# First attention stage: when scores may use the third PSUM bank, tensor-engine issue order within a step, and the split of denominator tiles

A Trainium2 kernel in raw Bass, reviewed for correctness before it was run.

## The reference

~~~python
import numpy as np
import jax
import jax.numpy as jnp
def _softmax(x, axis=-1):
    return jax.nn.softmax(x, axis=axis)
def _gelu(x):
    return jax.nn.gelu(x, approximate=True)
def _silu(x):
    return jax.nn.silu(x)
def _sigmoid(x):
    return jax.nn.sigmoid(x)
def _layernorm(x, axis=-1, eps=1e-05):
    m = jnp.mean(x, axis=axis, keepdims=True)
    v = jnp.var(x, axis=axis, keepdims=True)
    return (x - m) / jnp.sqrt(v + eps)
def _scatter_add(tgt, idx, src, axis=0):
    return tgt.at[idx].add(src)
def _segment_sum(src, seg, n):
    return jax.ops.segment_sum(src, seg, n)
kernel_name = 'mk_xattn_ffn_d2_seqx_r4_0936c1'
def setup_inputs(seed: int=0):
    np.random.seed(seed)
    _w = jnp.asarray
    def _rec_inputs():
        import jax
        import jax.numpy as jnp
        _rk = jax.random.key(seed)
        x = -0.0003929 + 0.9999 * jax.random.normal(jax.random.fold_in(_rk, 1), (4, 512, 512), jnp.float32)
        _lenS = 512 - jax.random.randint(jax.random.fold_in(_rk, 7), (4,), 0, max(1, 512 // 4) + 1, jnp.int32)
        _lenS2 = 1601 - jax.random.randint(jax.random.fold_in(_rk, 8), (4,), 0, max(1, 1601 // 4) + 1, jnp.int32)
        _ctx_2048P = jax.random.normal(jax.random.fold_in(_rk, 11), (4, 16, 512), jnp.float32)
        _ctx_2048c = jax.random.dirichlet(jax.random.fold_in(_rk, 511), 0.3 * jnp.ones((16,), jnp.float32), (4, 1601))
        _ctx_2048t = jnp.einsum('bsk,bkd->bsd', _ctx_2048c, _ctx_2048P)
        _ctx_2048t = _ctx_2048t * jax.lax.rsqrt(jnp.mean(jnp.square(_ctx_2048t)) + 1e-12) * 0.953939
        ctx_2048 = -0.000514642 + 1.00011 * (_ctx_2048t + 0.3 * jax.random.normal(jax.random.fold_in(_rk, 611), (4, 1601, 512), jnp.float32))
        _validS = jnp.arange(512)[None, :] < _lenS[:, None]
        _validS2 = jnp.arange(1601)[None, :] < _lenS2[:, None]
        _causal = jnp.tril(jnp.ones((512, 512), dtype=bool))
        mask_BxS2_ik0 = jnp.where(jnp.broadcast_to(_validS2[:, :], (4, 1601)), 0, 1).astype(jnp.int32)
        return (x, ctx_2048, mask_BxS2_ik0)
    x, ctx_2048, mask_BxS2_ik0 = _rec_inputs()
    def _L0_xattn_setup():
        import jax, jax.numpy as jnp
        import numpy as np
        NUM_HEADS = 16
        def _qdq(x):
            s = jnp.maximum(jnp.max(jnp.abs(x), axis=-1, keepdims=True) / 127.0, 1e-08)
            return jnp.clip(jnp.round(x / s), -127.0, 127.0) * s
        key = jax.random.key(seed)
        ks = jax.random.split(key, 8)
        B, N, M, D = (2, 1024, 128, 512)
        w_std = 0.02
        return {'x': jax.random.normal(ks[0], (B, N, D), jnp.float32), 'cond': jax.random.normal(ks[1], (B, M, D), jnp.float32), 'wq': jax.random.normal(ks[2], (D, D), jnp.float32) * w_std, 'bq': jax.random.normal(ks[3], (D,), jnp.float32) * w_std, 'wkv': jax.random.normal(ks[4], (2 * D, D), jnp.float32) * w_std, 'bkv': jax.random.normal(ks[5], (2 * D,), jnp.float32) * w_std, 'wp': jax.random.normal(ks[6], (D, D), jnp.float32) * w_std, 'bp': jax.random.normal(ks[7], (D,), jnp.float32) * w_std}
    _L0_xattn_all = _L0_xattn_setup()
    _L0_xattn_in = {k: v for k, v in _L0_xattn_all.items() if k in ('wq', 'bq', 'wkv', 'bkv', 'wp', 'bp')}
    del _L0_xattn_all
    def _L0_ffn_setup():
        import jax, jax.numpy as jnp
        import numpy as np
        D_MODEL = 512
        D_FF = 2048
        BATCH = 4
        SEQ = 512
        MAX_EXP = 4
        NUM_BITS = 8
        C_CHUNKS = 2
        SCALE = 0.1
        def _pow2_ternary(key, out_dim, in_dim, max_exp):
            k1, k2 = jax.random.split(key)
            t = jax.random.randint(k1, (out_dim, in_dim), -1, 2).astype(jnp.float32)
            e = jax.random.randint(k2, (out_dim, in_dim), 0, max_exp + 1).astype(jnp.float32)
            return t * jnp.exp2(-e)
        def _lookup_act(h):
            total_bits = NUM_BITS * C_CHUNKS
            qmax = 2 ** (total_bits - 1) - 1
            qmin = -2 ** (total_bits - 1)
            q = jnp.clip(jnp.round(h / SCALE), qmin, qmax)
            return jax.nn.gelu(q * SCALE)
        key = jax.random.key(seed)
        kx, k1, k2 = jax.random.split(key, 3)
        x = jax.random.normal(kx, (BATCH, SEQ, D_MODEL), dtype=jnp.float32)
        W1 = _pow2_ternary(k1, D_FF, D_MODEL, MAX_EXP)
        W2 = _pow2_ternary(k2, D_MODEL, D_FF, MAX_EXP)
        return {'x': x, 'W1': W1, 'W2': W2}
    _L0_ffn_all = _L0_ffn_setup()
    _L0_ffn_in = {k: v for k, v in _L0_ffn_all.items() if k in ('W1', 'W2')}
    del _L0_ffn_all
    def _L1_xattn_setup():
        import jax, jax.numpy as jnp
        import numpy as np
        import math
        H = 512
        NH = 16
        HD = H // NH
        EPS_LN = 1e-05
        RES_SCALE_MAX = 0.3
        def _nan_clean(x, lim=10000.0):
            return jnp.nan_to_num(x, nan=0.0, posinf=lim, neginf=-lim)
        key = jax.random.key(seed)
        ks = jax.random.split(key, 12)
        B, S, T = (4, 512, 64)
        std = 1.0 / math.sqrt(H)
        return {'hidden_states': jax.random.normal(ks[0], (B, S, H), jnp.float32), 'audio_tokens': jax.random.normal(ks[1], (B, T, H), jnp.float32), 'attention_mask': jax.random.randint(ks[2], (B, T), 0, 2, jnp.int32), 'Wq': jax.random.normal(ks[3], (H, H), jnp.float32) * std, 'bq': jnp.zeros((H,), jnp.float32), 'Wk': jax.random.normal(ks[4], (H, H), jnp.float32) * std, 'bk': jnp.zeros((H,), jnp.float32), 'Wv': jax.random.normal(ks[5], (H, H), jnp.float32) * std, 'bv': jnp.zeros((H,), jnp.float32), 'Wo': jax.random.normal(ks[6], (H, H), jnp.float32) * std, 'bo': jnp.zeros((H,), jnp.float32), 'ln_gamma': jnp.ones((H,), jnp.float32), 'ln_beta': jnp.zeros((H,), jnp.float32), 'residual_scale': jnp.float32(0.05)}
    _L1_xattn_all = _L1_xattn_setup()
    _L1_xattn_in = {k: v for k, v in _L1_xattn_all.items() if k in ('Wq', 'bq', 'Wk', 'bk', 'Wv', 'bv', 'Wo', 'bo', 'ln_gamma', 'ln_beta', 'residual_scale')}
    del _L1_xattn_all
    def _L1_ffn_setup():
        import jax, jax.numpy as jnp
        import numpy as np
        DIM = 512
        N_EXPERTS = 8
        TOP_K = 2
        key = jax.random.key(seed)
        ks = jax.random.split(key, 5)
        x = jax.random.normal(ks[0], (4, 1024, DIM), dtype=jnp.float32)
        W_up = jax.random.normal(ks[1], (DIM, DIM), dtype=jnp.float32) * (1.0 / np.sqrt(DIM))
        W_down = jax.random.normal(ks[2], (DIM, DIM), dtype=jnp.float32) * (1.0 / np.sqrt(DIM))
        W_gate = jax.random.normal(ks[3], (N_EXPERTS, DIM), dtype=jnp.float32) * (1.0 / np.sqrt(DIM))
        W_expert = jax.random.normal(ks[4], (DIM, DIM), dtype=jnp.float32) * (1.0 / np.sqrt(DIM))
        return {'x': x, 'W_up': W_up, 'W_down': W_down, 'W_gate': W_gate, 'W_expert': W_expert}
    _L1_ffn_all = _L1_ffn_setup()
    _L1_ffn_in = {k: v for k, v in _L1_ffn_all.items() if k in ('W_up', 'W_down', 'W_gate', 'W_expert')}
    del _L1_ffn_all
    return {'x': x, 'ctx_2048': ctx_2048, 'mask_BxS2_ik0': mask_BxS2_ik0, 'L0_xattn_wq': _L0_xattn_in['wq'], 'L0_xattn_bq': _L0_xattn_in['bq'], 'L0_xattn_wkv': _L0_xattn_in['wkv'], 'L0_xattn_bkv': _L0_xattn_in['bkv'], 'L0_xattn_wp': _L0_xattn_in['wp'], 'L0_xattn_bp': _L0_xattn_in['bp'], 'L0_ffn_W1': _L0_ffn_in['W1'], 'L0_ffn_W2': _L0_ffn_in['W2'], 'L1_xattn_Wq': _L1_xattn_in['Wq'], 'L1_xattn_bq': _L1_xattn_in['bq'], 'L1_xattn_Wk': _L1_xattn_in['Wk'], 'L1_xattn_bk': _L1_xattn_in['bk'], 'L1_xattn_Wv': _L1_xattn_in['Wv'], 'L1_xattn_bv': _L1_xattn_in['bv'], 'L1_xattn_Wo': _L1_xattn_in['Wo'], 'L1_xattn_bo': _L1_xattn_in['bo'], 'L1_xattn_ln_gamma': _L1_xattn_in['ln_gamma'], 'L1_xattn_ln_beta': _L1_xattn_in['ln_beta'], 'L1_xattn_residual_scale': _L1_xattn_in['residual_scale'], 'L1_ffn_W_up': _L1_ffn_in['W_up'], 'L1_ffn_W_down': _L1_ffn_in['W_down'], 'L1_ffn_W_gate': _L1_ffn_in['W_gate'], 'L1_ffn_W_expert': _L1_ffn_in['W_expert']}
def reference(x, ctx_2048, mask_BxS2_ik0, L0_xattn_wq, L0_xattn_bq, L0_xattn_wkv, L0_xattn_bkv, L0_xattn_wp, L0_xattn_bp, L0_ffn_W1, L0_ffn_W2, L1_xattn_Wq, L1_xattn_bq, L1_xattn_Wk, L1_xattn_bk, L1_xattn_Wv, L1_xattn_bv, L1_xattn_Wo, L1_xattn_bo, L1_xattn_ln_gamma, L1_xattn_ln_beta, L1_xattn_residual_scale, L1_ffn_W_up, L1_ffn_W_down, L1_ffn_W_gate, L1_ffn_W_expert):
    import jax
    import jax.numpy as jnp
    def _L0_xattn_ref(x, cond, wq, bq, wkv, bkv, wp, bp):
        import jax, jax.numpy as jnp
        import numpy as np
        NUM_HEADS = 16
        def _qdq(x):
            s = jnp.maximum(jnp.max(jnp.abs(x), axis=-1, keepdims=True) / 127.0, 1e-08)
            return jnp.clip(jnp.round(x / s), -127.0, 127.0) * s
        B, N, C = x.shape
        M = cond.shape[1]
        H = NUM_HEADS
        Dh = C // H
        q = _qdq(x) @ _qdq(wq).T + bq
        kv = cond @ wkv.T + bkv
        k, v = jnp.split(kv, 2, axis=-1)
        q = q.reshape(B, N, H, Dh)
        k = k.reshape(B, M, H, Dh)
        v = v.reshape(B, M, H, Dh)
        scale = 1.0 / np.sqrt(Dh)
        attn = jax.nn.softmax(jnp.einsum('bnhd,bmhd->bhnm', q, k) * scale, axis=-1)
        o = jnp.einsum('bhnm,bmhd->bnhd', attn, v).reshape(B, N, C)
        out = _qdq(o) @ _qdq(wp).T + bp
        return out
    def _L0_ffn_ref(x, W1, W2):
        import jax, jax.numpy as jnp
        import numpy as np
        D_MODEL = 512
        D_FF = 2048
        BATCH = 4
        SEQ = 512
        MAX_EXP = 4
        NUM_BITS = 8
        C_CHUNKS = 2
        SCALE = 0.1
        def _pow2_ternary(key, out_dim, in_dim, max_exp):
            k1, k2 = jax.random.split(key)
            t = jax.random.randint(k1, (out_dim, in_dim), -1, 2).astype(jnp.float32)
            e = jax.random.randint(k2, (out_dim, in_dim), 0, max_exp + 1).astype(jnp.float32)
            return t * jnp.exp2(-e)
        def _lookup_act(h):
            total_bits = NUM_BITS * C_CHUNKS
            qmax = 2 ** (total_bits - 1) - 1
            qmin = -2 ** (total_bits - 1)
            q = jnp.clip(jnp.round(h / SCALE), qmin, qmax)
            return jax.nn.gelu(q * SCALE)
        h = jnp.einsum('bsd,fd->bsf', x, W1)
        a = _lookup_act(h)
        return jnp.einsum('bsf,df->bsd', a, W2)
    def _L1_xattn_ref(hidden_states, audio_tokens, attention_mask, Wq, bq, Wk, bk, Wv, bv, Wo, bo, ln_gamma, ln_beta, residual_scale):
        import jax, jax.numpy as jnp
        import numpy as np
        import math
        H = 512
        NH = 16
        HD = H // NH
        EPS_LN = 1e-05
        RES_SCALE_MAX = 0.3
        def _nan_clean(x, lim=10000.0):
            return jnp.nan_to_num(x, nan=0.0, posinf=lim, neginf=-lim)
        B, S, _ = hidden_states.shape
        T = audio_tokens.shape[1]
        hs = _nan_clean(hidden_states).astype(jnp.float32)
        at = _nan_clean(audio_tokens).astype(jnp.float32)
        def proj(x, W, b, L):
            y = x @ W.T + b
            return y.reshape(B, L, NH, HD).transpose(0, 2, 1, 3)
        q = _nan_clean(proj(hs, Wq, bq, S))
        k = _nan_clean(proj(at, Wk, bk, T))
        v = _nan_clean(proj(at, Wv, bv, T))
        scale = max(math.sqrt(HD), 1e-08)
        scores = jnp.einsum('bhsd,bhtd->bhst', q, k) / scale
        scores = jnp.clip(scores, -50.0, 50.0)
        scores = jnp.nan_to_num(scores, nan=0.0, posinf=50.0, neginf=-50.0)
        attend = (attention_mask.astype(jnp.float32) > 0.5)[:, None, None, :]
        scores = jnp.where(attend, scores, -10000.0)
        scores = jnp.clip(scores, -50.0, 50.0)
        probs = jax.nn.softmax(scores, axis=-1)
        probs = jnp.nan_to_num(probs, nan=0.0, posinf=1.0, neginf=0.0)
        probs = probs / (probs.sum(axis=-1, keepdims=True) + 1e-08)
        ctx = jnp.einsum('bhst,bhtd->bhsd', probs, v)
        ctx = ctx.transpose(0, 2, 1, 3).reshape(B, S, H)
        delta = _nan_clean(ctx @ Wo.T + bo)
        rs = jnp.clip(residual_scale, 0.0, RES_SCALE_MAX)
        delta = rs * delta
        mu = delta.mean(axis=-1, keepdims=True)
        var = jnp.mean((delta - mu) ** 2, axis=-1, keepdims=True)
        delta = (delta - mu) / jnp.sqrt(var + EPS_LN) * ln_gamma + ln_beta
        return delta
    def _L1_ffn_ref(x, W_up, W_down, W_gate, W_expert):
        import jax, jax.numpy as jnp
        import numpy as np
        DIM = 512
        N_EXPERTS = 8
        TOP_K = 2
        logits = jnp.einsum('bsd,ed->bse', x, W_gate)
        routing_weights, selected_experts = jax.lax.top_k(logits, TOP_K)
        shared_out = jnp.einsum('bsd,od->bso', jax.nn.relu(jnp.einsum('bsd,od->bso', x, W_up)), W_down)
        rw = jax.nn.softmax(routing_weights, axis=-1)
        expert_out = jnp.einsum('bsd,do->bso', x, W_expert)
        moe_out = jnp.sum(rw, axis=-1, keepdims=True) * expert_out
        return shared_out + moe_out
    x = x + _L0_xattn_ref(_layernorm(x, axis=-1), ctx_2048, L0_xattn_wq, L0_xattn_bq, L0_xattn_wkv, L0_xattn_bkv, L0_xattn_wp, L0_xattn_bp)
    x = x + _L0_ffn_ref(_layernorm(x, axis=-1), L0_ffn_W1, L0_ffn_W2)
    x = x + _L1_xattn_ref(_layernorm(x, axis=-1), ctx_2048, mask_BxS2_ik0, L1_xattn_Wq, L1_xattn_bq, L1_xattn_Wk, L1_xattn_bk, L1_xattn_Wv, L1_xattn_bv, L1_xattn_Wo, L1_xattn_bo, L1_xattn_ln_gamma, L1_xattn_ln_beta, L1_xattn_residual_scale)
    x = x + _L1_ffn_ref(_layernorm(x, axis=-1), L1_ffn_W_up, L1_ffn_W_down, L1_ffn_W_gate, L1_ffn_W_expert)
    return x
_drawn_inputs = setup_inputs
def setup_inputs(seed=0):
    import zlib
    import numpy as np
    out = dict(_drawn_inputs(seed))
    spreads = {'L1_xattn_bq': (0.0, 2.0),
     'L1_xattn_bk': (0.0, 2.0),
     'L1_xattn_bv': (0.0, 2.0),
     'L1_xattn_bo': (0.0, 2.0),
     'L1_xattn_ln_gamma': (1.0, 0.6),
     'L1_xattn_ln_beta': (0.0, 2.0)}
    factors = {'L0_xattn_wq': 7.094,
     'L0_xattn_bq': 64.0,
     'L0_xattn_bkv': 5.631,
     'L0_xattn_bp': 2.737,
     'L1_xattn_Wq': 64.0,
     'L1_xattn_Wk': 64.0,
     'L1_xattn_Wv': 39.428,
     'L1_xattn_Wo': 36.935,
     'L1_ffn_W_up': 8.0,
     'L1_ffn_W_down': 8.0,
     'L1_ffn_W_gate': 64.0,
     'L1_ffn_W_expert': 7.388}
    for name, (base, spread) in spreads.items():
        noise = np.random.default_rng([zlib.crc32(name.encode()), seed]).standard_normal(out[name].shape)
        drawn = base * np.exp(spread * noise) if base else spread * noise
        out[name] = jnp.asarray(drawn.astype(out[name].dtype))
    for name, factor in factors.items():
        out[name] = (out[name] * factor).astype(out[name].dtype)
    return out
~~~

## The kernel before

This version passed the check below.

Parts that the change does not touch are left out, as marked.

~~~python
import math
from contextlib import ExitStack
from itertools import chain
import concourse.bass as bass
from concourse import mybir
F32 = mybir.dt.float32
F32R = mybir.dt.float32r
BF16 = mybir.dt.bfloat16
I32 = mybir.dt.int32
ALU = mybir.AluOpType
ACT = mybir.ActivationFunctionType
AX = mybir.AxisListType
P = 128
B, S, D, T, H, FF, NE = 4, 512, 512, 1601, 16, 2048, 8
DH = D // H
KT = D // P
RT = S // P
HPG = P // DH
NG = H // HPG
UNITS = B * NG
TT = -(-T // P)
TP = T + T % 2
TROWS = [min(P, T - P * i) for i in range(TT)]
KCH = [(0, 402), (402, 400), (802, 400), (1202, 400)]
MCH, MW, MV = [0, 400, 800, 1200], 402, 401
FT = FF // P
SUMS = NG * HPG * S // P
MAGIC = 12582912.0
ROOT = float(DH) ** 0.5
EPS = 1e-5
# ... lines 31 to 101 left out
def build(nc, a, out):
    with ExitStack() as stack:
        V, A, M, G, Y = nc.vector, nc.scalar, nc.tensor, nc.gpsimd, nc.sync
        psum = stack.enter_context(nc.psum_tensor("psum", [P, 8, 512], F32))
        bank = lambda i: psum[:, i, :]
        def allocator(scope, side=None):
            return lambda name, shape, dt=F32: scope.enter_context(nc.sbuf_tensor(name, shape, dt, side=side))
        def same_place(sbuf, first, second):
            with ExitStack() as brief:
                one = allocator(brief)(*first)
            two = sbuf(*second)
            return one, two
        constant = allocator(stack)
        ident = constant("ident", [P, P])
        minus_half = constant("minus_half", [P, RT])
        def scratch(name, shape, dt=F32):
            return nc.dram_tensor(name, shape, dt).ap()
# ... lines 119 to 133 left out
        def opened(stage):
            mine, held = [], ExitStack()
            def sem(name):
                mine.append(held.enter_context(nc.semaphore(f"{stage}_{name}")))
# ... lines 138 to 239 left out
        G_done = stack.enter_context(nc.semaphore("ident_zeroed"))
# ... lines 241 to 293 left out
        def kv_and_q_projection(context, rows, next_k, next_q, win_max):
            with ExitStack() as scope:
                sbuf = allocator(scope)
                sem, close = opened("a")
                TILES = 2 * (NG * len(KCH) + TT)
                WP = 3
# ... lines 300 to 303 left out
                NV = 3
# ... lines 305 to 338 left out
                FIRST_JOB, JOB_TICKS, LATE = 18, 4, 10
# ... lines 340 to 354 left out
                MAXIMA_AT, ONE_WINDOW, EARLIER, IN_PAIRS = 25, 11, 6, (14, 17, 20, 23, 26)
# ... lines 356 to 389 left out
                def pe_program():
# ... lines 391 to 401 left out
                    def maxima():
# ... lines 403 to 406 left out
                        for i in range(HPG * RT * 2):
# ... lines 408 to 418 left out
                            m.then_inc(max_ps, 1)
                            if i not in IN_PAIRS:
                                yield
                        M.wait_ge(columns, 2)
# ... lines 423 to 645 left out
                def dve_program():
# ... lines 647 to 706 left out
                    def maxima():
                        for _ in range(MAXIMA_AT):
                            yield
                        for i in range(HPG * RT * 2):
# ... lines 711 to 714 left out
                            if i == ONE_WINDOW:
                                V.wait_ge(q_split, B * NG)
                                zeroed = own.after(V.memset(max_cols, 0.0))
                            if i not in IN_PAIRS and i + 1 < HPG * RT * 2:
                                yield
                        V.wait_ge(own.sem, zeroed)
# ... lines 721 to 910 left out
                        for _ in chain(side, more):
                            pass
                    for _ in beside:
                        pass
                    for s in range(2):
                        Y.wait_ge(k_stored[s], 32 * B * NG)
                    Y.wait_ge(q_stored, 32 * UNITS)
                    Y.wait_ge(wp_stored, 32)
                    Y.wait_ge(h_stored, 32 * len(halved))
                    Y.wait_ge(unit_1_landed, 16 * 6)
                pe_program()
                act_program()
                dve_program()
                pool_program()
                sp_program()
                close()
                return v_stored
        def attention_0(next_k, next_q, win_max, first, v_stored):
            NQ, NSLOT, NPROBS, LAG, CLOSE_AT, TURN_AT, WINDOWS = 3, 3, 8, 2, 4, 11, 3
            LAST_SUM, CODES_AT, ROWS_AT = 1, 3, 5
            with ExitStack() as scope:
                sbuf = allocator(scope)
                sem, close = opened("b")
                k_st = [*next_k, sbuf("k_st02", [P, HPG, TP], F32R)]
                q_st = [*next_q, sbuf("q_st02", [P, HPG, S], F32R)]
                v_st = [sbuf(f"v_st0{s}", [P, TT, P]) for s in range(2)]
                probs = [sbuf(f"probs0{i}", [P, HPG, S]) for i in range(NPROBS)]
                pooled = [sbuf(f"pooled0{i}", [P, HPG, S]) for i in range(2)]
                ones = sbuf("ones0", [P, DH])
                acc_sb, den_sb = sbuf("acc_sb0", [P, S]), sbuf("den_sb0", [P, S])
                rec = sbuf("rec0", [P, RT, HPG])
                o_sb = sbuf("o_sb0", [P, RT, P])
                max_pair = sbuf("max_pair", [P, RT, HPG, 2])
                max_cols = sbuf("max_cols", [P, RT, P])
                own = Chain(sem("dve_own"))
                set_up, rows_set = sem("set_up"), sem("rows_set")
                kq_landed = [sem(f"kq_landed{s}") for s in range(NSLOT)]
                v_landed = [sem(f"v_landed{s}") for s in range(2)]
                scored, exp_done = sem("scored"), sem("exp_done")
                tile_read, pool_added, summed = sem("tile_read"), sem("pool_added"), sem("summed")
                accumulated, acc_copied, den_copied = sem("accumulated"), sem("acc_copied"), sem("den_copied")
                closed_ps, o_done, o_stored = sem("closed_ps"), sem("o_done"), sem("o_stored")
                max_ps, max_done, columns = sem("max_ps"), sem("max_done"), sem("columns")
                turned_ps, turned = sem("turned_ps"), sem("turned")
                nm = Norm(sbuf, sem, "first")
                tables, o_landed, x_landed, row_max = sem("tables"), sem("o_landed"), sem("x_landed"), sem("row_max")
                o_coded, q_ps, q_turned = sem("o_coded"), sem("q_ps"), sem("q_turned")
                y_ps, y_done, normed = sem("y_ps"), sem("y_done"), sem("normed")
                score_banks, windows = Banks((0, 1, 7)), Banks((1, 2))
                window = lambda slot: psum[:, 2 * slot:2 * slot + 2, :]
                acc, den = bank(6), bank(7)
                def tile(u, t):
                    return u * TT + t
                def score(u, t, j):
                    return tile(u, t) * HPG + j
                def max_window(u, i):
                    return (u - 1) * HPG * RT * 2 + i
                def three_banks(u, t):
                    return 5 <= t < pooled_tiles(u) + LAG
                def window_of(i):
                    j, rest = divmod(i, RT * 2)
                    return j, rest // 2, rest % 2
                def windows_at(t):
                    return range(min(t * WINDOWS, HPG * RT * 2), min((t + 1) * WINDOWS, HPG * RT * 2))
                def pooled_tiles(u):
                    return 11 if u < UNITS - 1 else 7
                def kq_count(u):
                    return 32 * NQ * (u // NSLOT + (u % NSLOT == 2))
                def adds(u):
                    return sum(pooled_tiles(v) - 1 for v in range(u))
                def pool_reads(u, t):
                    return adds(u) + max(t, 1)
                def steps():
                    for i in range(UNITS * TT + LAG):
                        u, t = divmod(i, TT)
                        vu, vt = divmod(i - LAG, TT)
                        yield (u, t) if u < UNITS else None, (vu, vt) if vu >= 0 else None
                def pe_program():
                    def max_of(u, i):
                        s, (j, r, c) = u % NSLOT, window_of(i)
                        slot, free = windows.take(("max", u, i))
                        if free:
                            M.wait_ge(*free)
                        if i == 0 and u >= 2:
                            M.wait_ge(kq_landed[s], kq_count(u))
                        for w in range(2):
                            start = MCH[2 * c + w]
                            m = M.matmul(window(slot)[:, w, 0:MW], q_st[s][0:96, j, r * P:(r + 1) * P],
                                         k_st[s][0:96, j, start:start + MW], start=True, stop=True)
                        m.then_inc(max_ps, 1)
                        windows.freed_by(max_done, max_window(u, i) + 1)
                    def turn(u):
                        slot, free = windows.take(("turn", u))
                        if free:
                            M.wait_ge(*free)
                        M.wait_ge(columns, 2 * u)
                        for r in range(RT):
                            m = M.transpose(window(slot)[:, 0, r * P:(r + 1) * P], max_cols[:, r, :], ident[:])
                        m.then_inc(turned_ps, 1)
                        windows.freed_by(turned, 2 * u)
                    def closing(u):
                        slot, free = windows.take(("close", u))
                        M.wait_ge(*free)
                        M.wait_ge(den_copied, u + 1)
                        for w, src in enumerate((acc_sb, den_sb)):
                            for r in range(RT):
                                m = M.transpose(window(slot)[:, w, r * P:(r + 1) * P], src[:, r * P:(r + 1) * P],
                                                ident[:])
                        m.then_inc(closed_ps, 1)
                        windows.freed_by(o_done, u + 1)
                    def scores(u, t, j):
                        s, rows = u % NSLOT, TROWS[t]
                        slot, free = score_banks.take(("score", u, t, j), among=(0, 1, 7) if three_banks(u, t) else (0, 1))
                        if free:
                            M.wait_ge(*free)
                        if u == 1 and t == j == 0:
                            M.wait_ge(rows_set, 32)
                        if u and t == 0 and j % 2 == 0:
                            M.wait_ge(turned, 2 * (u - 1) + j // 2 + 1)
                        M.matmul(bank(slot)[0:rows, :], k_st[s][:, j, t * P:t * P + rows], q_st[s][:, j, :],
                                 start=True, stop=True).then_inc(scored, 1)
                        score_banks.freed_by(exp_done, score(u, t, j) + 1)
                    def values(u, t):
                        rows, pr = TROWS[t], probs[tile(u, t) % NPROBS]
                        if t == 0:
                            M.wait_ge(v_landed[u % 2], 32 * (u // 2 + 1))
                            if u:
                                M.wait_ge(acc_copied, u)
                        M.wait_ge(exp_done, score(u, t, HPG))
                        for j in range(HPG):
                            m = M.matmul(acc[j * DH:(j + 1) * DH, :], v_st[u % 2][0:rows, t, j * DH:(j + 1) * DH],
                                         pr[0:rows, j, :], start=(t == 0), stop=(t == TT - 1))
                        if t < pooled_tiles(u):
                            m.then_inc(tile_read, 1)
                            return
                        if t == TT - 1:
                            m.then_inc(accumulated, 1)
                        if t == pooled_tiles(u):
                            if u == 0:
                                M.wait_ge(set_up, 1)
                            _, free = score_banks.take(("sum", u), among=(7,))
                            M.wait_ge(*free)
                            score_banks.freed_by(den_copied, u + 1)
                        for j in range(HPG):
                            m = M.matmul(den[j * DH:(j + 1) * DH, :], ones[0:rows, :], pr[0:rows, j, :],
                                         start=(t == pooled_tiles(u)), stop=False)
                        m.then_inc(tile_read, 1)
                    def last_sum(u):
                        M.wait_ge(pool_added, adds(u + 1))
                        for j in range(HPG):
                            m = M.matmul(den[j * DH:(j + 1) * DH, :], ones[:], pooled[u % 2][:, j, :], start=False, stop=True)
                        m.then_inc(summed, 1)
                    def quantising():
                        for half in range(2):
                            windows.take(("quantised", half))
                            windows.freed_by(o_coded, 1)
                    def first_codes():
                        for half in range(2):
                            slot, free = windows.take(("codes", half))
                            M.wait_ge(*free)
                            for w in range(2):
                                m = transposes(window(slot)[:, w, :], first.cols, 2 * half + w)
                            m.then_inc(q_ps, 1)
                            windows.freed_by(q_turned, half + 1)
                    def first_projection():
                        for half in range(2):
                            slot, free = windows.take(("first", half))
                            M.wait_ge(*free)
                            if half == 0:
                                M.wait_ge(tables, 16 * 3)
                                M.wait_ge(q_turned, 2)
                            for w in range(2):
                                rows = slice((2 * half + w) * P, (2 * half + w + 1) * P)
                                m = products(window(slot)[:, w, :], [(first.oq_t[:, k, rows], first.wt[:, k, :])
                                                                     for k in range(KT)])
                            m.then_inc(y_ps, 1)
                            windows.freed_by(y_done, 2 * half + 2)
                    for now, behind in steps():
                        coming = [(now[0] + 1, i) for i in windows_at(now[1])] if now and now[0] + 1 < UNITS else []
                        if now:
                            scores(*now, 0)
                        if coming:
                            max_of(*coming[0])
                        if now:
                            scores(*now, 1)
                        if coming[1:]:
                            max_of(*coming[1])
                        if behind:
                            values(*behind)
                            if behind[1] == LAST_SUM and behind[0]:
                                last_sum(behind[0] - 1)
                        if now:
                            scores(*now, 2)
                        if coming[2:]:
                            max_of(*coming[2])
                        if now:
                            scores(*now, 3)
                            if now[1] == CLOSE_AT and now[0]:
                                closing(now[0] - 1)
                            if now[1] == TURN_AT and now[0] + 1 < UNITS:
                                turn(now[0] + 1)
                            if now == (UNITS - 2, TURN_AT):
                                quantising()
                            if now == (UNITS - 1, CODES_AT):
                                first_codes()
                            if now == (UNITS - 1, ROWS_AT):
                                first_projection()
                    last_sum(UNITS - 1)
                    closing(UNITS - 1)
                def act_program():
                    def exps(u, t):
                        rows, i = TROWS[t], tile(u, t)
                        if i >= NPROBS:
                            A.wait_ge(tile_read, i - NPROBS + 1)
                            pu, pt = divmod(i - NPROBS, TT)
                            if pt < pooled_tiles(pu):
                                A.wait_ge(pool_added, pool_reads(pu, pt))
                        for j in range(HPG):
                            A.wait_ge(scored, score(u, t, j) + 1)
                            A.activation(probs[i % NPROBS][0:rows, j, :],
                                         bank(score_banks.where["score", u, t, j])[0:rows, :], ACT.Exp,
                                         scale=1.0 / ROOT).then_inc(exp_done, 1)
                    def copy_acc(u):
                        A.wait_ge(accumulated, u + 1)
                        if u:
                            A.wait_ge(closed_ps, u)
                        A.activation(acc_sb[:], acc, ACT.Copy).then_inc(acc_copied, 1)
                    def copy_den(u):
                        A.wait_ge(summed, u + 1)
                        A.activation(den_sb[:], den, ACT.Copy).then_inc(den_copied, 1)
                    for now, behind in steps():
                        if now:
                            exps(*now)
                        if behind and behind[1] == TT - 1:
                            copy_acc(behind[0])
                        if behind and behind[1] == LAST_SUM and behind[0]:
                            copy_den(behind[0] - 1)
                    copy_den(UNITS - 1)
                def dve_program():
                    def max_of(u, i):
                        j, r, c = window_of(i)
                        V.wait_ge(max_ps, max_window(u, i) + 1)
                        V.tensor_reduce(win_max[:, r, j, c:c + 1], window(windows.where["max", u, i])[:, :, 0:MV],
                                        AX.XY, ALU.max).then_inc(max_done, 1)
                    def turn(u):
                        turn_on_dve(own, win_max, max_pair, max_cols, columns, (max_done, max_window(u + 1, 0)))
                    def spread(u):
                        V.wait_ge(turned_ps, u)
                        spread_on_dve(window(windows.where["turn", u])[:, 0, :], q_st[u % NSLOT], turned)
                    def closing(u):
                        ps = window(windows.where["close", u])
                        if u:
                            V.wait_ge(o_done, u)
                        V.wait_ge(closed_ps, u + 1)
                        s = own.after(V.reciprocal(rec[:], ps[:, 1, 0:S:DH].rearrange("p (r j) -> p r j", j=HPG)))
                        if u:
                            V.wait_ge(o_stored, 16 * u)
                        V.wait_ge(own.sem, s)
                        V.tensor_tensor(o_sb[:].rearrange("p r (j d) -> p (r j) d", d=DH),
                                        ps[:, 0, :].rearrange("p (n d) -> p n d", d=DH),
                                        rec[:].rearrange("p r j -> p (r j)").unsqueeze(2).to_broadcast([P, RT * HPG, DH]),
                                        ALU.mult).then_inc(o_done, 1)
                    def quantised(half):
                        return window(windows.where["quantised", half])
                    def first_maxima():
                        V.wait_ge(o_landed, 16)
                        V.wait_ge(max_done, max_window(UNITS, 0))
                        V.tensor_reduce(quantised(0)[:, 0, 0:RT], first.cols[:], AX.X, ALU.max,
                                        apply_absolute_value=True).then_inc(row_max, 1)
                    def quantise():
                        V.wait_ge(row_max, 1)
                        s = own.after(V.tensor_scalar(first.step[:], quantised(0)[:, 0, 0:RT], 1.0 / 127.0, 1e-8,
                                                      ALU.mult, ALU.max))
                        V.wait_ge(own.sem, s)
                        s = own.after(V.reciprocal(first.recip[:], first.step[:]))
                        V.wait_ge(turned, 2 * (UNITS - 1))
                        V.wait_ge(own.sem, s)
                        for r in range(RT):
                            s = own.after(V.tensor_scalar(quantised(r // 2)[:, r % 2, :], first.cols[:, r, :],
                                                          first.recip[:, r:r + 1], 127.0, ALU.mult, ALU.min))
                        for half in range(2):
                            V.wait_ge(own.sem, s)
                            s = own.after(V.tensor_scalar(quantised(half), quantised(half), -127.0, MAGIC,
                                                          ALU.max, ALU.add))
                        for half in range(2):
                            V.wait_ge(own.sem, s)
                            m = V.tensor_scalar(first.cols[:, 2 * half:2 * half + 2, :], quantised(half), MAGIC, None,
                                                ALU.subtract)
                        m.then_inc(o_coded, 1)
                    def first_codes():
                        for half in range(2):
                            V.wait_ge(q_ps, half + 1)
                            V.tensor_copy(first.oq_t[:, 2 * half:2 * half + 2, :],
                                          window(windows.where["codes", half])).then_inc(q_turned, 1)
                    def first_rows():
                        V.wait_ge(tables, 16 * 3)
                        V.wait_ge(x_landed, 16)
                        for r in range(RT):
                            if r % 2 == 0:
                                V.wait_ge(y_ps, r // 2 + 1)
                            y = window(windows.where["first", r // 2])[:, r % 2, :]
                            s = own.after(V.scalar_tensor_tensor(out=y, in0=y, scalar=first.step[:, r:r + 1],
                                                                 in1=first.w_row[:], op0=ALU.mult, op1=ALU.mult))
                            V.wait_ge(own.sem, s)
                            s = own.after(V.tensor_tensor(y, y, first.bp[:], ALU.add))
                            V.wait_ge(own.sem, s)
                            V.tensor_tensor(first.rows[:, r, :], y, first.rows[:, r, :], ALU.add).then_inc(y_done, 1)
                    s = own.after(V.memset(max_cols[:], 0.0))
                    V.memset(ones[:], 1.0).then_inc(set_up, 1)
                    V.wait_ge(own.sem, s)
                    for now, behind in steps():
                        if now and now[0] + 1 < UNITS:
                            for i in windows_at(now[1]):
                                max_of(now[0] + 1, i)
                        if now and now[1] == CLOSE_AT and now[0]:
                            closing(now[0] - 1)
                        if now and now[1] == TURN_AT - 1 and now[0] + 1 < UNITS:
                            turn(now[0] + 1)
                        if now == (UNITS - 2, TURN_AT - 1):
                            first_maxima()
                        if now and now[1] == TURN_AT and now[0] + 1 < UNITS:
                            spread(now[0] + 1)
                        if now == (UNITS - 2, TURN_AT):
                            quantise()
                        if now == (UNITS - 1, CODES_AT):
                            first_codes()
                        if now == (UNITS - 1, ROWS_AT):
                            first_rows()
                            V.wait_ge(y_done, RT)
                            for _ in norm_on_dve(own, nm, first.rows, first.cols, 0, normed):
                                pass
                    closing(UNITS - 1)
                def pool_program():
                    for u in range(UNITS):
                        for k in range(1, pooled_tiles(u)):
                            G.wait_ge(exp_done, score(u, k, HPG))
                            if k == 1:
                                if u >= 2:
                                    G.wait_ge(summed, u - 1)
                                before = probs[tile(u, 0) % NPROBS]
                            else:
                                G.wait_ge(pool_added, adds(u) + k - 1)
                                before = pooled[u % 2]
                            G.tensor_tensor(pooled[u % 2][:], before[:], probs[tile(u, k) % NPROBS][:],
                                            ALU.add).then_inc(pool_added, 1)
                    root_on_pool(nm, 0)
                def sp_program():
                    def load_kq(u):
                        s = u % NSLOT
                        for quarter in range(NQ):
                            rows = slice(quarter * DH, (quarter + 1) * DH)
                            load(k_st[s][rows, :, :], (k_hi, k_lo, k_hi)[quarter][0][u].rearrange("(j d) t -> d j t", d=DH),
                                 kq_landed[s])
                            load(q_st[s][rows, :, :], (q_hi, q_hi, q_lo)[quarter][0][u].rearrange("(j d) t -> d j t", d=DH),
                                 kq_landed[s])
                    def load_v(u):
                        v_src = v_rows[0][u // NG][:, (u % NG) * P:(u % NG + 1) * P]
                        load(v_st[u % 2][:, 0:TT - 1, :], v_src[0:(TT - 1) * P, :].rearrange("(t p) c -> p t c", p=P),
                             v_landed[u % 2])
                        load(v_st[u % 2][0:TROWS[-1], TT - 1, :], v_src[(TT - 1) * P:T, :], v_landed[u % 2])
                    def store_o(u):
                        Y.wait_ge(o_done, u + 1)
                        store(rows_of(o_rows_0, u // NG)[:, :, (u % NG) * P:(u % NG + 1) * P], o_sb[:], o_stored)
                    load_v(0)
                    load_v(1)
                    for s, v in enumerate(v_stored):
                        Y.wait_ge(v, 16 * len(range(s, B * 2 * TT, len(v_stored))))
                    for s in (1, 2):
                        load(k_st[s][96:128, :, :], k_st[0][96:128, :, :], rows_set)
                    for u in range(UNITS):
                        if u == 1:
                            clear_retired()
                        if u + 2 < UNITS:
                            if u + 2 >= NSLOT:
                                Y.wait_ge(scored, score(u, 0, 0))
# ... lines 1286 to 1797 left out
        def attention_1(k_st, q_st, early_v, bound, cols, acc_sb, den_sb, carried, last, probs_at_end, beta, rows_given):
            n, NQ, NSLOT = 1, 4, 3
            POOLED = [0, 1, 3, 4, 6, 7, 9, 10]
            FIRST_SUM, W, NPROBS = 2, 2, 6
            HALVES = HPG // W
            HIGH_PARTS = {(UNITS - 1, TT * HALVES - 4): (0,), (UNITS - 1, TT * HALVES - 3): (1, 2), (UNITS - 1, TT * HALVES - 2): (3,)}
            PER_TURN, ACC_COPY, DEN_COPY, LAST_SUM = 3, (1, 0), (2, 2), 2
            VALUES = [[-2], [-1], [0, 1], [2], [3, 4], [5], [6, 7], [8], [9, 10]]
            TURNS, SUM_LATER = len(VALUES), TT - 3
            with ExitStack() as scope:
# ... lines 1808 to 1832 left out
                def v_count(u):
                    return 32 * (u // 2 + 1) - (0 if u % 2 else 32)
                def pooled_tiles(u):
                    return POOLED if u < UNITS - 1 else POOLED[:-4]
                def adds(u):
                    return sum(len(pooled_tiles(v)) - 1 for v in range(u))
                def pool_reads(u, t):
                    return adds(u) + max(pooled_tiles(u).index(t), 1)
                def inverting(u):
                    return u // NG - 1 if u % NG == 1 and u > NG else None
# ... lines 1843 to 1848 left out
                def values(u, t):
# ... lines 1850 to 1855 left out
                    for j in range(HPG):
                        m = M.matmul(acc[j * DH:(j + 1) * DH, :], v_st[u % 2][0:rows, t, j * DH:(j + 1) * DH],
                                     pr[0:rows, j, :], start=(t == 0), stop=(t == TT - 1))
                    if t in pooled_tiles(u):
                        m.then_inc(tile_read, 1)
                    elif t == TT - 1:
                        m.then_inc(accumulated, 1)
                def sums(u, t):
                    if t not in pooled_tiles(u):
                        rows, pr = TROWS[t], probs[tile(u, t) % NPROBS]
                        if t == FIRST_SUM and u:
# ... lines 1867 to 1885 left out
                def pe_program():
                    def take(key):
# ... lines 1888 to 1890 left out
                        return psum[:, 2 * slot:2 * slot + 2, :]
                    def scores(u, t, half):
                        s, rows, j = u % NSLOT, TROWS[t], half * W
                        ps = take(("score", u, t, half))
# ... lines 1895 to 1905 left out
                    for u, k, halves, behind in turns():
                        for half in halves:
                            scores(*half)
                        for tile_behind in behind:
                            values(*tile_behind)
# ... lines 1911 to 1940 left out
                def dve_program():
                    def clip(u, t, half):
# ... lines 1943 to 1946 left out
                        if half == 0 and i >= NPROBS:
                            V.wait_ge(tile_read, i - NPROBS + 1)
                            pu, pt = divmod(i - NPROBS, TT)
                            if pt in pooled_tiles(pu):
                                V.wait_ge(pool_added, pool_reads(pu, pt))
                        V.wait_ge(scored, score(u, t, half) + 1)
# ... lines 1953 to 1959 left out
                    for u, k, halves, _ in turns():
                        for half in halves:
                            clip(*half)
                        if k == 0 and inverting(u) is not None:
                            V.wait_ge(den_landed, 16 * (inverting(u) + 1))
                            V.reciprocal(cols.rec[:], cols.den[:]).then_inc(divided, 1)
# ... lines 1966 to 1969 left out
                def pool_program():
                    for u in range(UNITS):
                        for k in range(1, len(pooled_tiles(u))):
                            t = pooled_tiles(u)[k]
                            this = probs[tile(u, t) % NPROBS]
                            G.wait_ge(exp_done, score(u, t, HALVES))
# ... lines 1976 to 1982 left out
                            G.tensor_tensor(pooled[u % 2][:], before[:], this[:], ALU.add).then_inc(pool_added, 1)
                            if k == 2 and inverting(u) is not None:
                                if u == NG + 1:
                                    G.wait_ge(set_up, 2)
# ... lines 1987 to 2008 left out
                def sp_program():
# ... lines 2010 to 2024 left out
                    for u in range(UNITS):
# ... lines 2026 to 2031 left out
                        if u + 1 < UNITS:
                            if u + 1 >= NSLOT:
                                Y.wait_ge(scored, score(u + 2 - NSLOT, 0, 0))
                            load_kq(u + 1)
                        if inverting(u - 1) is not None:
                            Y.wait_ge(inverted, inverting(u - 1) + 1)
                            store(sums_of(rec_d, inverting(u - 1)), cols.rec[:], rec_stored)
# ... lines 2039 to 2042 left out
                        if u:
# ... lines 2044 to 2051 left out
                            store(den_d[u - 1], den_sb[0:P:DH, :], den_stored)
                            if inverting(u + 1) is not None:
                                Y.wait_ge(den_stored, 16 * u)
                                if inverting(u + 1):
# ... lines 2056 to 2071 left out
        def out_projection_and_ffn_1(sem, close, spare, w, cols, bo, gamma, beta, w_landed, rows_given, last, ending,
                                     load_half):
            with ExitStack() as scope:
# ... lines 2075 to 2104 left out
                PAUSE = 2
# ... lines 2106 to 2540 left out
def kernel(**inputs):
# ... lines 2542 to 2545 left out
    args = {k[3:]: nc.dram_tensor(k, v.shape, mybir.dt.from_np(v.dtype), kind="ExternalInput").ap()
            for k, v in arrays.items()}
    result = nc.dram_tensor("result", (B, S, D), F32, kind="ExternalOutput").ap()
# ... lines 2549 to 2551 left out
~~~

## The change

The change aims to keep the tensor engine better fed in the first attention stage. Scores may rotate over three PSUM banks from an earlier tile of each unit, and in those steps the score matmuls are issued in adjacent pairs, with the row-maximum windows, closing and turning work placed around them. VectorE drains its windows in the matching new order. Odd units also hand one more tile's denominator sum from GpSimd to the tensor engine, to even out the load.

~~~diff
--- before.py
+++ after.py
@@ -965,16 +965,16 @@
                     return tile(u, t) * HPG + j
                 def max_window(u, i):
                     return (u - 1) * HPG * RT * 2 + i
                 def three_banks(u, t):
-                    return 5 <= t < pooled_tiles(u) + LAG
+                    return 3 <= t < pooled_tiles(u) + LAG
                 def window_of(i):
                     j, rest = divmod(i, RT * 2)
                     return j, rest // 2, rest % 2
                 def windows_at(t):
                     return range(min(t * WINDOWS, HPG * RT * 2), min((t + 1) * WINDOWS, HPG * RT * 2))
                 def pooled_tiles(u):
-                    return 11 if u < UNITS - 1 else 7
+                    return 11 - u % 2 if u < UNITS - 1 else 7
                 def kq_count(u):
                     return 32 * NQ * (u // NSLOT + (u % NSLOT == 2))
                 def adds(u):
                     return sum(pooled_tiles(v) - 1 for v in range(u))
@@ -1086,12 +1086,15 @@
                             m.then_inc(y_ps, 1)
                             windows.freed_by(y_done, 2 * half + 2)
                     for now, behind in steps():
                         coming = [(now[0] + 1, i) for i in windows_at(now[1])] if now and now[0] + 1 < UNITS else []
-                        if now:
+                        paired = now and three_banks(*now)
+                        if now and not paired:
                             scores(*now, 0)
                         if coming:
                             max_of(*coming[0])
+                        if paired:
+                            scores(*now, 0)
                         if now:
                             scores(*now, 1)
                         if coming[1:]:
                             max_of(*coming[1])
@@ -1099,17 +1102,20 @@
                             values(*behind)
                             if behind[1] == LAST_SUM and behind[0]:
                                 last_sum(behind[0] - 1)
                         if now:
-                            scores(*now, 2)
-                        if coming[2:]:
-                            max_of(*coming[2])
-                        if now:
-                            scores(*now, 3)
                             if now[1] == CLOSE_AT and now[0]:
                                 closing(now[0] - 1)
                             if now[1] == TURN_AT and now[0] + 1 < UNITS:
                                 turn(now[0] + 1)
+                            if not paired:
+                                scores(*now, 2)
+                        if coming[2:]:
+                            max_of(*coming[2])
+                        if now:
+                            if paired:
+                                scores(*now, 2)
+                            scores(*now, 3)
                             if now == (UNITS - 2, TURN_AT):
                                 quantising()
                             if now == (UNITS - 1, CODES_AT):
                                 first_codes()
@@ -1218,13 +1224,15 @@
                     s = own.after(V.memset(max_cols[:], 0.0))
                     V.memset(ones[:], 1.0).then_inc(set_up, 1)
                     V.wait_ge(own.sem, s)
                     for now, behind in steps():
-                        if now and now[0] + 1 < UNITS:
-                            for i in windows_at(now[1]):
-                                max_of(now[0] + 1, i)
+                        coming = [(now[0] + 1, i) for i in windows_at(now[1])] if now and now[0] + 1 < UNITS else []
+                        for one in coming[:2]:
+                            max_of(*one)
                         if now and now[1] == CLOSE_AT and now[0]:
                             closing(now[0] - 1)
+                        for one in coming[2:]:
+                            max_of(*one)
                         if now and now[1] == TURN_AT - 1 and now[0] + 1 < UNITS:
                             turn(now[0] + 1)
                         if now == (UNITS - 2, TURN_AT - 1):
                             first_maxima()
~~~

## The check

The check is the build for the chip, then a run in the instruction-level simulator with its race detector on. The run must end, and the outputs must be finite and agree with the reference within bounds. The ways it can end:

A. it passes
B. a data race: two accesses to the same memory (SBUF, PSUM or DRAM) that nothing orders, a PSUM bank conflict among them
C. a semaphore race: a wait that different increments can meet, or an increment or clear that is not ordered with a wait and can change what the wait sees
D. deadlock or hang: instructions wait on each other for ever, whether the build finds the cycle, the simulator stops, or the run times out
E. NaN or inf turns up in an output or on the way
F. wrong values: finite, but they differ from the reference by more than the check allows
G. a read of memory that was never written or still holds another tile's data, or an access out of bounds
H. the build refuses the kernel: no space, an operand or instruction that the hardware rules do not allow, or a check of the builder such as low-precision accumulation
I. the chip stops the program with an error

## The review, before the run

**Bank 7, the least trusted place.** `den = bank(7)` is also the third score bank in `Banks((0, 1, 7))`. The new `three_banks` admits it at `3 <= t`, where it was `5 <= t`.

Bank 7's other owner is the denominator. `values` takes it with `score_banks.take(("sum", u), among=(7,))` and releases it with `freed_by(den_copied, u + 1)`. That increment comes from `copy_den(u)` on ScalarE, which first does `A.wait_ge(summed, u + 1)`. `summed` comes from `last_sum(u)` on TensorE.

The step at which this happens follows from `LAG = 2` and `LAST_SUM = 1`. `behind[1] == 1` coincides with `now[1] == 3`, so both `last_sum(u-1)` and `copy_den(u-1)` sit in step t=3 of unit u.

Trace of u=1:
- `pooled_tiles(0)` is 11 and TT is 13, so `values(0, 11)` runs in step (1, 0). It takes bank 7 with release (den_copied, 1).
- Steps (1, 0) to (1, 2) use `among=(0, 1)`.
- In step (1, 3) `paired` is true. TensorE issues `max_of(*coming[0])`, then `scores(1, 3, 0)` with `among=(0, 1, 7)`.
- The body of `Banks` is not shown. If it takes the bank unused longest, that is bank 7, and TensorE stops at `den_copied >= 1`.
- `last_sum(0)` comes after scores 0 and 1 in the same TensorE program. ScalarE therefore never gets `summed >= 1`, and `den_copied` stays 0.

The position inside the step does not rescue it. ScalarE runs `exps(1, 3)` for all four j before `copy_den(0)`, and each waits on `scored`. Any of the four scores of t=3 placed in bank 7 therefore waits on a copy that is queued behind that score's own exponential. Four consecutive takes over three banks reach bank 7 under any rotation.

With the old bound of 5, and even with 4, `copy_den` belongs to an earlier step and the cycle does not exist. Unit 0 is harmless because bank 7 has no earlier denominator there.

**Denominator split.** `11 - u % 2` gives 10 for odd units below 15, and the last unit keeps 7. `adds`, `pool_reads`, the GpSimd loop, `start=(t == pooled_tiles(u))` and the `tile_read` branches all call the same function. Each tile still gives exactly one `tile_read`. Tiles 10 to 12 go to `den`, and GpSimd covers tiles 0 to 9. Safe.

**Upper end of the three-bank range.** Scores may use bank 7 while t < pooled+2. The "sum" take falls in step pooled+2 and waits on the last `exp_done` for that bank. Safe.

**Windows around closing.** TensorE now takes max0, max1, close, max2 at t=4. VectorE does `coming[:2]`, `closing`, `coming[2:]`, which is the same order. The close window's release comes from an earlier `max_done`, and `den_copied` would come from step 3. `max_window` counts keep their order. Safe.

**Turn.** `windows_at(10)` is range(30, 32) and `windows_at(11)` is empty, so moving `turn` ahead of the third window changes nothing against VectorE. It still waits on `columns`, which VectorE raises in step 10. Safe.

**Score order.** Scores are still issued j = 0 to 3 per tile, so the cumulative `scored` and `exp_done` counts match.

**probs and pooled.** Reuse after 8 tiles still waits on `tile_read` and on `pool_added` where GpSimd reads the tile. `pooled[u % 2]` waits on `summed`. Safe.

**Shapes, dtypes, numerics.** No operand, tile or SBUF allocation changes. Moving one tile's sum to TensorE only changes the summation order. GpSimd never reads the one-row tile 12.

**Remaining doubt.** Only a `take` rule that avoids bank 7 for all four scores of t=3 would escape the cycle.

A 5%, B 2%, C 1%, D 89%, E 0.5%, F 1%, G 0.5%, H 0.5%, I 0.5%.
Forecast: D.

## The result

The version deadlocked.

~~~text
DeadlockException: Deadlock detected!
simulate(): machine quiescent with 57 timeline(s) still parked — deadlock:
  core 0 I-10903: parked on SemWait { wait: SyncWait { sync_type: semaphore, id: 170, ant_name: Some("b_scored"), wait_mode: sem_ge_imm, wait_value: Some(65), wait_reg: None }, receive_overhead_ns: 8 }
  core 0 I-10905: parked on DeviceAcquire { device: Engine { engine: Activation, component: WAIT_STAGE }, role: OTHER, parts: DeviceParts { mask: 65535, mode: 0 } }
  core 0 I-10907: parked on DeviceAcquire { device: Engine { engine: Activation, component: WAIT_STAGE }, role: OTHER, parts: DeviceParts { mask: 65535, mode: 0 } }
  core 0 I-10909: parked on DeviceAcquire { device: Engine { engine: Activation, component: WAIT_STAGE }, role: OTHER, parts: DeviceParts { mask: 65535, mode: 0 } }
  core 0 I-10911: parked on DeviceAcquire { device: Engine { engine: Activation, component: WAIT_STAGE }, role: OTHER, parts: DeviceParts { mask: 65535, mode: 0 } }
  core 0 I-10914: parked on DeviceAcquire { device: Engine { engine: Activation, component: WAIT_STAGE }, role: OTHER, parts: DeviceParts { mask: 65535, mode: 0 } }
  core 0 I-12957: parked on SemWait { wait: SyncWait { sync_type: semaphore, id: 181, ant_name: Some("b_max_ps"), wait_mode: sem_ge_imm, wait_value: Some(43), wait_reg: None }, receive_overhead_ns: 7 }
  core 0 I-12959: parked on DeviceAcquire { device: Engine { engine: DVE, component: WAIT_STAGE }, role: OTHER, parts: DeviceParts { mask: 65535, mode: 0 } }
  core 0 I-12961: parked on DeviceAcquire { device: Engine { engine: DVE, component: WAIT_STAGE }, role: OTHER, parts: DeviceParts { mask: 65535, mode: 0 } }
  core 0 I-12963: parked on DeviceAcquire { device: Engine { engine: DVE, component: WAIT_STAGE }, role: OTHER, parts: DeviceParts { mask: 65535, mode: 0 } }
  core 0 I-12965: parked on DeviceAcquire { device: Engine { engine: DVE, component: WAIT_STAGE }, role: OTHER, parts: DeviceParts { mask: 65535, mode: 0 } }
  core 0 I-12967: parked on DeviceAcquire { device: Engine { engine: DVE, component: WAIT_STAGE }, role: OTHER, parts: DeviceParts { mask: 65535, mode: 0 } }
  core 0 I-12969: parked on DeviceAcquire { device: Engine { engine: DVE, component: WAIT_STAGE }, role: OTHER, parts: DeviceParts { mask: 65535, mode: 0 } }
  core 0 I-12971: parked on DeviceAcquire { device: Engine { engine: DVE, component: WAIT_STAGE }, role: OTHER, parts: DeviceParts { mask: 65535, mode: 0 } }
  core 0 I-12973: parked on DeviceAcquire { device: Engine { engine: DVE, component: WAIT_STAGE }, role: OTHER, parts: DeviceParts { mask: 65535, mode: 0 } }
[cut]
~~~

## The repair

A later version passed the same check. Against the failing version:

~~~diff
--- before.py
+++ after.py
@@ -960,19 +960,19 @@
                 window = lambda slot: psum[:, 2 * slot:2 * slot + 2, :]
                 acc, den = bank(6), bank(7)
                 def tile(u, t):
                     return u * TT + t
                 def score(u, t, j):
                     return tile(u, t) * HPG + j
                 def max_window(u, i):
                     return (u - 1) * HPG * RT * 2 + i
                 def three_banks(u, t):
-                    return 3 <= t < pooled_tiles(u) + LAG
+                    return 4 <= t < pooled_tiles(u) + LAG
                 def window_of(i):
                     j, rest = divmod(i, RT * 2)
                     return j, rest // 2, rest % 2
                 def windows_at(t):
                     return range(min(t * WINDOWS, HPG * RT * 2), min((t + 1) * WINDOWS, HPG * RT * 2))
                 def pooled_tiles(u):
                     return 11 - u % 2 if u < UNITS - 1 else 7
                 def kq_count(u):
                     return 32 * NQ * (u // NSLOT + (u % NSLOT == 2))
~~~

## Why

**The lines.** The fault is the new lower bound in `three_banks`, `return 3 <= t < pooled_tiles(u) + LAG`. It lets the scores of tile 3 take bank 7 while that bank still belongs to the previous unit's denominator.

With T = 1601, `TT` is 13; `HPG` is 4 and `RT` is 4. `values(0, 11)` runs in step (1, 0) and takes bank 7 for `den`. The bank is released by `score_banks.freed_by(den_copied, u + 1)`, which for u = 0 means `den_copied >= 1`.

**Code order in step (1, 3).**
- TensorE, with `paired` true: `max_of(*coming[0])`, `scores(1, 3, 0)`, `scores(1, 3, 1)`, `max_of(*coming[1])`, `values(1, 1)`, then `last_sum(0)`, which raises `summed`.
- ScalarE: `exps(1, 3)`, whose four exponentials each wait on `scored`, then `copy_den(0)`, which waits on `summed` and raises `den_copied`.

The waiter is `scores(1, 3, 0)`. Both things it needs come later: `last_sum(0)` in its own queue, and `copy_den(0)` behind the exponential of that same score. There are thus two cycles, one through `summed` and one through `scored`.

**The tool's numbers.** ScalarE is parked on `b_scored` >= 65. `score(1, 3, 0) + 1` is (13 + 3) * 4 + 0 + 1 = 65.

VectorE is parked on `b_max_ps` >= 43. `max_window(2, 10) + 1` is 32 + 10 + 1 = 43. `windows_at(3)` is range(9, 12), so window 9 was finished and window 10 never was. TensorE issues `scores(1, 3, 0)` directly after window 9, so it stands there.

**Why it must be bank 7.** At t = 3 and u = 1 the only wait in `scores` is `M.wait_ge(*free)`. A release of bank 0 or 1 by an earlier score needs `exp_done` of at most 64. ScalarE has already passed scores 0 to 63, so such a wait would be met. What remains is bank 7 and `den_copied`. The body of `Banks` is left out and the printed message is cut, so TensorE's own parked line does not appear; this step is by elimination.

**The repair.** Its one line, `return 4 <= t < pooled_tiles(u) + LAG`, removes both cycles. Tile 3 goes back to banks 0 and 1. The earliest score that can wait on `den_copied` is in step (u, 4), after `last_sum(u-1)` on TensorE and `copy_den(u-1)` on ScalarE, both in step (u, 3). The holder then stands before the waiter in both queues, so this is a cure and not a silencing.

The new bound also turns `paired` off at t = 3. That is a side effect: in the unpaired order `last_sum` would still follow scores 0 and 1, so the order alone would not free a score waiting on bank 7 (that combination was not run).

**Not involved.** `11 - u % 2` stays in the passing version. So do the paired order, the earlier `closing` and `turn`, and VectorE's split of `coming`.

## On a chip

The chip would hang as well, because the wait can never be met in the order the code gives each engine. This rests on the code and on the Trainium skill's "Debugging Trainium Hangs", which names an unsatisfiable set of semaphore waits as a cause of kernel hangs; no chip run is shown.

## The review in hindsight

The review was right, and the place it trusted least was the fault. The deciding step was to put `last_sum(u-1)` and `copy_den(u-1)` into the same step as the newly admitted tile, from `LAG = 2` and `LAST_SUM = 1`: "both `last_sum(u-1)` and `copy_den(u-1)` sit in step t=3 of unit u". It then checked ScalarE's order inside that step and found the copy behind all four exponentials.

It predicted TensorE stopping at `scores(1, 3, 0)` if `Banks` takes the bank unused longest. The `b_scored` >= 65 line fits exactly that score. It allowed for the hidden `take` rule by arguing that any of the four scores placed in bank 7 would close the cycle.

It also said that a bound of 4 would have no cycle, which is the bound the repaired version passed with. The parts it called safe, the denominator split and the moved windows among them, remain in that version. One detail in it is wrong: it calls tile 12 a one-row tile, while `TROWS[12]` is 1601 - 12 * 128 = 65. The forecast does not rest on it, and GpSimd does not read that tile in any unit.

## What to carry to other kernels

When a change lets a buffer be reused earlier, find the step in which its previous owner releases it. Then check, in each engine's program, that every instruction on the path to the release stands before the first instruction that may wait for it, directly or through another engine. Being in the same step is not enough: here one step's difference in the bound separated a deadlock from a pass. Turning the parked wait values back into loop indices shows which instruction an engine stopped at, where its wait is printed.
